# Pre-layernorm causal attention, then a gated feed-forward on 4-bit quantised operands

A Trainium2 kernel in raw Bass, and a series of changes to it. Each change is traced through the code, then its result is given.

At build time `make_plan` writes one list of steps, in which scores run ahead of probabilities and setup, feed-forward and transpose steps are paced in between by `between`. `share_banks` then gives every step of `SHARED_USERS` a PSUM bank, a use number and the number of drains that must precede it. Each engine walks the same list and issues its own part: TensorE fills PSUM, ScalarE and VectorE drain it, GpSimd clears buffers and shares the splitting and quantising work, and the sync engine moves data by DMA. Scores use a ring of three banks, probabilities another of three, bank 6 accumulates and bank 7 is shared. Order between and within engines comes from semaphore counts such as `shared_filled`, `shared_drained` and `den_done`, which are computed from the list.

## The inputs

The reference program's inputs, by name, type and shape:

~~~text
L0_attn_x: float32 [1, 2048, 128]
L0_attn_Wq: float32 [128, 128]
L0_attn_Wkv: float32 [256, 128]
L0_attn_Wo: float32 [128, 128]
L0_ffn_w_gate: float32 [352, 128]
L0_ffn_w_up: float32 [352, 128]
L0_ffn_w_down: float32 [128, 352]
~~~

## The kernel

This version passes the check below. Parts that the changes do not touch are left out, as marked.

~~~python
from contextlib import ExitStack
import concourse.bass as bass
from concourse import mybir
F32 = mybir.dt.float32
BF16 = mybir.dt.bfloat16
I32 = mybir.dt.int32
U32 = mybir.dt.uint32
ALU = mybir.AluOpType
ACT = mybir.ActivationFunctionType
AX_X = mybir.AxisListType.X
P = 128
N, D = 2048, 128
HEADS, DH = 16, 8
INNER = 352
CHUNK = 512
TILES = CHUNK // P
CHUNKS = N // CHUNK
QUAD = 4
QUADS = HEADS // QUAD
BLOCK = 16
XB = D // BLOCK
HB = INNER // BLOCK
LN_EPS = 1e-5
DEN_EPS = 1e-8
MASKED = -3.0e38
Q_PARTS = (0, 0, 1, 1, 0, 2)
K_PARTS = (0, 1, 0, 1, 2, 0)
MAX_ROW = DH * len(Q_PARTS)
SCORE_RING = 3
PROB_RING = 3
PROB_BANK = SCORE_RING
ACC_BANK = 6
SHARED_BANK = 7
P_RING = 14
GROUP = 2
GROUPS = TILES // GROUP
GW = GROUP * P
HALF = INNER // 2
MAX_WAIT = 8
OUT_WAIT = 3
SHARED_GAP = 2
URGENT = 4
SETUP_BY = 0.55
FFN_RATE = (1.0, 0.52, 0.52, 0.52)
Q_BUFS = 3
PV_LAG = 2
MARGIN = 4096
EXPONENT = 0x7F800000
ROUND_BASE = 1.5 * 2.0 ** 22
TIE_DOWN = 1.0 - 2.0 ** -22
W_ROWS = 88
W_TILES = 2 * INNER // W_ROWS
W_JOBS = W_TILES // 2
Q_STEPS = 10
POOL_STEPS = (7, 8)
DOWN_TILES = ((0, 128), (128, 128), (256, 96))
def make_plan():
    units = [(c, g) for c in range(CHUNKS) for g in range(QUADS)]
    scores, score_end, cost = [], [], 0
    for u, (c, g) in enumerate(units):
        for t in range(TILES):
            for h in range(QUAD):
                for kg in range(c + 1):
                    w = CHUNK if kg < c else (t + 1) * P
                    cost += w
                    scores.append((("score", u, c, g, t, h, kg, w), cost))
        score_end.append(cost)
    probs, prob_start, pcost = [], [], 0
    for u, (c, g) in enumerate(units):
        prob_start.append(pcost)
        last = TILES * (c + 1)
        for kt in range(last):
            off = max(0, kt - TILES * c) * P
            pcost += QUAD * (CHUNK - off)
            probs.append((u, c, g, kt, off, kt == last - 1, pcost))
    prob_start.append(pcost)
    def score_target(p):
        for u in range(len(units)):
            if p < prob_start[u + 1]:
                a = score_end[u] + MARGIN
                b = (score_end[u + 1] if u + 1 < len(units) else score_end[u]) + MARGIN
                return a + (b - a) * (p - prob_start[u]) / (prob_start[u + 1] - prob_start[u])
        return cost + MARGIN
    setup = {c: [("ln_stats", c), ("ln_rstd", c)] + [("clear", c, g) for g in range(QUADS)] + [("ln_norm", c), ("x_T", c), ("proj_q", c), ("proj_k", c),
                 ("rest_1", c, 0), ("part_2", c, 0), ("part_3", c, 0), ("spread", c, 0),
                 ("rest_1", c, 1), ("part_2", c, 1), ("part_3", c, 1), ("spread", c, 1), ("proj_v", c)]
             for c in range(CHUNKS)}
    def quant(*jobs):
        return [("quant", job, i) for i in range(Q_STEPS) for job in jobs]
    weights = quant(("w", 0), ("w", 1)) + quant(("w", 2), ("w", 3)) + [("w_T", 0), ("w_T", 1)]
    weights += quant(("wd", 0), ("wd", 1)) + [("wd_T",)]
    def gate_up(c, t):
        return [("gate_up", c, t, 0), ("h_mul", c, t, 0), ("gate_up", c, t, 1), ("h_mul", c, t, 1)]
    def ffn(c):
        s = [(k, c, n) for k in ("attn_T", "out_proj", "f_stats", "f_rstd", "f_norm") for n in range(GROUPS)]
        s += quant(*[("x", c, n) for n in range(GROUPS)]) + [("f_T", c, n) for n in range(GROUPS)]
        for t in range(0, TILES, 2):
            s += gate_up(c, t) + gate_up(c, t + 1) + quant(("h", c, t), ("h", c, t + 1))
            s += [("h_T", c, t), ("down", c, t), ("h_T", c, t + 1), ("down", c, t + 1)]
        return s
    plan = []
    scores_at = [0, 0]
    later = []
    queues = {"setup": [], "ffn": []}
    credit = {"setup": 0.0, "ffn": 0.0}
    since_shared = [0]
    def place_scores(target):
        while scores_at[0] < len(scores) and scores_at[1] < target:
            step, total = scores[scores_at[0]]
            if step[3:7] == (0, 0, 0, 0) and step[2] > 0:
                place_all("setup")
            plan.append(step)
            scores_at[:] = scores_at[0] + 1, total
            if scores_at[0] == len(scores) or scores[scores_at[0]][0][1] != step[1]:
                plan.append(("max", *step[1:4]))
                later.append([MAX_WAIT, ("max_T", *step[1:4])])
    def place_all(name):
        plan.extend(queues[name])
        queues[name].clear()
    def between(rate):
        since_shared[0] += 1
        for e in later:
            e[0] -= 1
        ripe = [e for e in later if e[0] <= 0]
        for e in ripe:
            if e[1][0] not in SHARED_USERS or since_shared[0] >= SHARED_GAP or e[0] < -URGENT:
                later.remove(e)
                if e[1][0] == "ffn_starts":
                    queues["ffn"] += ffn(e[1][1])
                    continue
                plan.append(e[1])
                if e[1][0] in SHARED_USERS:
                    since_shared[0] = 0
                    return
        for name in ("setup", "ffn"):
            credit[name] = min(credit[name] + rate[name], 4)
            while queues[name] and credit[name] >= 1:
                if queues[name][0][0] in SHARED_USERS and since_shared[0] < SHARED_GAP:
                    break
                step = queues[name].pop(0)
                plan.append(step)
                credit[name] -= 1
                if step[0] in SHARED_USERS:
                    since_shared[0] = 0
                    break
    def place_pv():
        v = waiting.pop(0)
        plan.append(("pv", *v))
        if v[-1]:
            u, c, g = v[:3]
            plan.append(("acc", u, c, g))
            later.append([OUT_WAIT, ("out_T", u, c, g)])
            later.append([OUT_WAIT + 2, ("attn_norm", u, c, g)])
            if g == QUADS - 1 and c < CHUNKS - 1:
                later.append([OUT_WAIT + 4, ("ffn_starts", c)])
    plan += setup[0]
    waiting = []
    place_scores(score_target(0))
    for u, c, g, kt, off, is_last, end in probs:
        if kt == 0:
            if g == 0:
                if c == 0:
                    queues["ffn"] += weights
                rate = {"setup": 0, "ffn": FFN_RATE[c]}
                if c + 1 < CHUNKS:
                    queues["setup"] += setup[c + 1]
                    rate["setup"] = len(setup[c + 1]) / (SETUP_BY * QUADS * QUAD * TILES * (c + 1))
            for e in [e for e in later if e[1][0] == "max_T" and e[1][1] <= u]:
                later.remove(e)
                plan.append(e[1])
        start = score_target(end - QUAD * (CHUNK - off))
        for h in range(QUAD):
            plan.append(("prob", u, c, g, kt, off, h))
            place_scores(start + (score_target(end) - start) * (h + 1) / QUAD)
            if h == 1 and len(waiting) >= PV_LAG:
                place_pv()
            between(rate)
        waiting.append((u, c, g, kt, off, is_last))
    while waiting:
        place_pv()
    place_all("ffn")
    plan += [e[1] for e in later] + ffn(CHUNKS - 1)
    return plan
SHARED_USERS = {"x_T", "proj_q", "proj_k", "proj_v", "max_T", "out_T", "attn_T", "out_proj",
                "f_T", "gate_up", "h_T", "down", "w_T", "wd_T"}
DRAINED_BY = {"out_T": "attn_norm", "gate_up": "h_mul"}
def share_banks(steps):
    plan, use_of, drains, holder, moved = [], {}, [0] * 8, [None] * 8, set()
    early = None
    scores_left = sum(s[0] == "score" for s in steps)
    started, turn = False, 0
    for step in steps:
        if step in moved:
            continue
        if step[0] in SHARED_USERS:
            banks = (SHARED_BANK,) if started and scores_left else (SHARED_BANK, *range(SCORE_RING))
            turn += 1
            b = banks[turn % len(banks)]
            if holder[b]:
                moved.add(holder[b])
                plan.append(holder[b])
            holder[b] = (DRAINED_BY[step[0]], *step[1:]) if step[0] in DRAINED_BY else None
            use_of[step] = (len(use_of), b, drains[b])
            drains[b] += 1
        elif step[0] == "score":
            if not started:
                early = set(use_of), list(drains)
            started = True
            scores_left -= 1
        holder = [None if x == step else x for x in holder]
        plan.append(step)
    return plan, use_of, *early
def bass_preln_attention_fp4_ffn(nc, x, wq_t, wk_t, wv_t, wo_t, w_gate, w_up, w_down, out):
    plan, use_of, before_scores, early_drains = share_banks(make_plan())
    score_users = range(SCORE_RING)
    score_no = {s: i for i, s in enumerate(s for s in plan if s[0] == "score")}
    prob_no = {s[1:]: i for i, s in enumerate(s for s in plan if s[0] == "prob")}
    step_done, done_by = {}, {"vec": 0, "pool": 0}
    jobs = []
    for s in plan:
        if s[0] == "quant":
            job, i = s[1:]
            eng = "pool" if i in POOL_STEPS and job[0] in "xh" and job[1] < CHUNKS - 1 else "vec"
            done_by[eng] += 1
            step_done[job, i] = (eng, done_by[eng])
            if i == 0:
                jobs.append(job)
    pv_no = {s: i for i, s in enumerate(s for s in plan if s[0] == "pv")}
    last_score = {}
    for s, i in score_no.items():
        last_score[s[1]] = i + 1
    probs_until = {s[1]: i + 1 for s, i in prob_no.items()}
    last_pv = {s[1]: i + 1 for s, i in pv_no.items()}
    diag_no = {}
    for s in prob_no:
        _, c, _, kt, _, _ = s
        if kt >= TILES * c:
            diag_no[s] = len(diag_no) + 1
    max_T = {s[1]: s for s in plan if s[0] == "max_T"}
    out_T = {s[1]: s for s in plan if s[0] == "out_T"}
    pv_user = {}
    for s, n in pv_no.items():
        _, u, c, g, kt, off, _ = s
        for h in range(QUAD):
            pv_user[prob_no[(u, c, g, kt, off, h)]] = n
    with ExitStack() as ctx:
        def sb(name, shape, dt):
            return ctx.enter_context(nc.sbuf_tensor(name, shape, dt))
        def psum(name, shape, dt):
            return ctx.enter_context(nc.psum_tensor(name, shape, dt))
        def sem(name):
            return ctx.enter_context(nc.semaphore(name))
        QP = sb("QP", [P, 2, HEADS, CHUNK], BF16)
        KP = sb("KP", [P, HEADS, N], BF16)
        V1 = sb("V1", [P, N // P, HEADS, DH + 1], F32)
        probs = sb("probs", [P, P_RING, CHUNK], F32)
        x_sb = sb("x_sb", [P, 2, TILES, D], F32)
        wqk = sb("wqk", [P, 2, D], F32)
        wv = sb("wv", [P, D], F32)
        wo = sb("wo", [P, D], F32)
        wgu_in = sb("wgu_in", [W_ROWS, W_TILES, D], F32)
        wd_in = sb("wd_in", [P, INNER], F32)
        wgu_T = sb("wgu_T", [P, 2 * INNER], F32)
        wd_T = sb("wd_T", [P, len(DOWN_TILES), P], F32)
        ident = sb("ident", [P, P], F32)
        ident_b = sb("ident_b", [P, P], BF16)
        mask_b = sb("mask_b", [P, P], BF16)
        minus_half = sb("minus_half", [P, TILES], F32)
        stats = sb("stats", [P, TILES, 6], F32)
        mean_var = sb("mean_var", [P, TILES, 2], F32)
        var_eps = sb("var_eps", [P, TILES], F32)
        rstd = sb("rstd", [P, TILES], F32)
        xn = sb("xn", [P, TILES, D], F32)
        xn_T = sb("xn_T", [P, CHUNK], F32)
        qk_full = sb("qk_full", [P, 2, CHUNK], F32)
        qk_rest = sb("qk_rest", [P, 2, CHUNK], F32)
        parts = sb("parts", [P, 2, 3, CHUNK], BF16)
        part_max = sb("part_max", [P, 2, TILES, QUAD, CHUNKS], F32)
        neg_max = sb("neg_max", [P, 2, TILES, QUAD], F32)
        neg_rest = sb("neg_rest", [P, 2, TILES, QUAD], F32)
        neg_parts = sb("neg_parts", [P, 2, TILES, 3, QUAD], BF16)
        neg_row = sb("neg_row", [3 * QUAD, 2, CHUNK], BF16)
        acc_sb = sb("acc_sb", [P, CHUNK], F32)
        den = sb("den", [P, TILES, QUAD], F32)
        rden = sb("rden", [P, TILES, QUAD], F32)
        attn = sb("attn", [P, 2, TILES, D], F32)
        attn_T = sb("attn_T", [P, 2, GW], F32)
        x1 = sb("x1", [P, 2, GROUP, D], F32)
        f_stats = sb("f_stats", [P, 2, GROUP, 6], F32)
        f_mean_var = sb("f_mean_var", [P, 2, GROUP, 2], F32)
        f_var_eps = sb("f_var_eps", [P, 2, GROUP], F32)
        f_rstd = sb("f_rstd", [P, 2, GROUP], F32)
        fx = sb("fx", [P, 2, GW], F32)
        q_a = sb("q_a", [P, Q_BUFS, INNER], F32)
        q_m = sb("q_m", [P, Q_BUFS, INNER], F32)
        q_scale = sb("q_scale", [P, Q_BUFS, 3, HB], F32)
        fxq_T = sb("fxq_T", [P, 2, GW], F32)
        th = sb("th", [P, 2, INNER], F32)
        hg = sb("hg", [P, 2, INNER], F32)
        hq_T = sb("hq_T", [P, 2, len(DOWN_TILES), P], F32)
        y_sb = sb("y_sb", [P, 2, D], F32)
        ps = psum("ps", [P, 8, CHUNK], F32)
        x_loaded = [sem(f"x_loaded{b}") for b in range(2)]
        w_loaded = sem("w_loaded")
        wf_loaded = sem("wf_loaded")
        idents_ready = sem("idents_ready")
        ops_cleared = [sem(f"ops_cleared{op}") for op in range(2)]
        v_cleared = sem("v_cleared")
        pool_chain = sem("pool_chain")
        stats_done, means_done, rstd_done, xn_done = sem("stats_done"), sem("means_done"), sem("rstd_done"), sem("xn_done")
        shared_filled = sem("shared_filled")
        shared_drained = {b: sem(f"shared_drained{b}") for b in (*range(SCORE_RING), SHARED_BANK)}
        rest_done, part2_done, part3_done = sem("rest_done"), sem("part2_done"), sem("part3_done")
        qk_spread = sem("qk_spread")
        score_filled, score_reduced = sem("score_filled"), sem("score_reduced")
        neg_max_done, neg_parts_done, neg_spread = sem("neg_max_done"), sem("neg_parts_done"), sem("neg_spread")
        prob_filled, prob_done, diag_masked = sem("prob_filled"), sem("prob_done"), sem("diag_masked")
        acc_cleared = sem("acc_cleared")
        pv_done, acc_drained = sem("pv_done"), sem("acc_drained")
        den_done, rden_done = sem("den_done"), sem("rden_done")
        f_stats_done, f_means_done, f_rstd_done, f_norm_done = (
            sem("f_stats_done"), sem("f_means_done"), sem("f_rstd_done"), sem("f_norm_done"))
        quant_done = {"vec": sem("quant_done_vec"), "pool": sem("quant_done_pool")}
        tanh_done = sem("tanh_done")
        silu_done = sem("silu_done")
        y_stored = [sem(f"y_stored{b}") for b in range(2)]
        def filled(step):
            return use_of[step][0] + 1
        def wait_drained(eng, step):
            _, b, before = use_of[step]
            eng.wait_ge(shared_drained[b], before + 1)
        def wait_quant(eng, job, i=Q_STEPS - 1):
            by, n = step_done[job, i]
            eng.wait_ge(quant_done[by], n)
        def blocks(ap):
            return ap.rearrange("p (b k) -> p b k", k=BLOCK)
        def quant_views(job):
            if job[0] == "w":
                data, rows = wgu_in[:, 2 * job[1]:2 * job[1] + 2].rearrange("p r k -> p (r k)"), W_ROWS
            elif job[0] == "wd":
                data, rows = wd_in[:, job[1] * HALF:(job[1] + 1) * HALF], P
            elif job[0] == "x":
                data, rows = fx[:, job[2]], P
            else:
                data, rows = hg[:, job[2] % 2], P
            n, k = data.shape[-1], jobs.index(job) % Q_BUFS
            small = [q_scale[0:rows, k, j, 0:n // BLOCK] for j in range(3)]
            return data, q_a[0:rows, k, 0:n], q_m[0:rows, k, 0:n], small, rows, n // BLOCK
        x_view = x.rearrange("(c t p) d -> c p t d", t=TILES, p=P)
        out_view = out.rearrange("(c t p) d -> c t p d", t=TILES, p=P)
        def split(eng, unit, step):
            kind, c, op = step
            if kind == "rest_1":
                wait_drained(eng, ("proj_q" if op == 0 else "proj_k", c))
                if c > 0:
                    eng.wait_ge(part3_done, 2 * (c - 1) + op + 1)
                unit.tensor_tensor(qk_rest[:, op], qk_full[:, op], parts[:, op, 0], ALU.subtract).then_inc(rest_done, 1)
            else:
                eng.wait_ge(part2_done, 2 * c + op + 1)
                unit.tensor_tensor(parts[:, op, 2], qk_rest[:, op], parts[:, op, 1],
                                   ALU.subtract).then_inc(part3_done, 1)
        def quantise(eng, unit, job, i):
            data, a, m, (amax, scale, inv), rows, nb = quant_views(job)
            def per_block(ap):
                return ap.unsqueeze(2).broadcast_to([rows, nb, BLOCK])
            done = quant_done[step_done[job, i][0]]
            if i > 0:
                wait_quant(eng, job, i - 1)
            else:
                j = jobs.index(job)
                if j >= Q_BUFS:
                    wait_quant(eng, jobs[j - Q_BUFS])
                if job[0] in ("w", "wd"):
                    eng.wait_ge(wf_loaded, 48)
                elif job[0] == "x":
                    eng.wait_ge(f_norm_done, GROUP * (GROUPS * job[1] + job[2] + 1))
                else:
                    for half in range(2):
                        wait_drained(eng, ("gate_up", *job[1:], half))
            if i == 0:
                ins = unit.tensor_reduce(amax, blocks(data), AX_X, ALU.max, apply_absolute_value=True)
            elif i == 1:
# ... lines 383 to 395 left out
            elif i == 8:
                ins = unit.tensor_tensor(a, a, m, ALU.subtract)
            else:
                ins = unit.tensor_tensor(blocks(data), blocks(a), per_block(scale), ALU.mult)
            ins.then_inc(done, 1)
        block = ctx.enter_context(nc.Block())
        @block.sync
        def _(sp):
# ... lines 404 to 412 left out
            stored = 0
            for step in plan:
                if step[0] == "ln_stats" and step[1] > 0:
                    c = step[1]
                    sp.wait_ge(xn_done, TILES * c)
                    sp.dma_start(x_sb[:, 0], x_view[c]).then_inc(x_loaded[0], 16)
                elif step[0] == "attn_T" and step[2] == 0:
                    c = step[1]
                    if c > 0:
# ... lines 422 to 424 left out
                elif step[0] == "spread":
                    _, c, op = step
                    sp.wait_ge(part3_done, 2 * c + op + 1)
                    sp.wait_ge(ops_cleared[op], QUADS * (c + 1))
                    dst, which = ((QP[:, c % 2], Q_PARTS), (KP[:, :, c * CHUNK:(c + 1) * CHUNK], K_PARTS))[op]
                    for r, part in enumerate(which):
                        sp.dma_start(dst[DH * r:DH * r + DH, :, :], parts[:, op, part, :]).then_inc(qk_spread, 16)
                elif step[0] == "max_T":
                    _, u, c, g = step
                    wait_drained(sp, step)
# ... lines 435 to 443 left out
        SPREADS = 16 * (len(Q_PARTS) + len(K_PARTS))
        @block.gpsimd
        def _(pool):
            chain = [0]
            def link(ins):
                chain[0] += 1
                ins.then_inc(pool_chain, 1)
                return chain[0]
            def clear(c, g):
                heads = slice(g * QUAD, (g + 1) * QUAD)
                if c >= 2:
                    pool.wait_ge(prob_filled, probs_until[c - 2])
                nc.gpsimd.memset(QP[:, c % 2, heads].bitcast(U32), 0).then_inc(ops_cleared[0], 1)
                nc.gpsimd.memset(KP[:, heads, c * CHUNK:(c + 1) * CHUNK].bitcast(U32),
                                 0x3F803F80).then_inc(ops_cleared[1], 1)
                nc.gpsimd.memset(V1[:, c * TILES + g, :, DH:DH + 1], 1.0).then_inc(v_cleared, 1)
# ... lines 460 to 469 left out
            nc.gpsimd.tensor_copy(ident_b[:], ident[:]).then_inc(idents_ready, 1)
            for step in plan:
                kind = step[0]
                if kind == "ln_rstd":
# ... lines 474 to 490 left out
                elif kind == "clear":
                    clear(step[1], step[2])
                elif kind in ("rest_1", "part_3") and step[1] > 0:
                    split(pool, nc.gpsimd, step)
                elif kind == "quant" and step_done[step[1:]][0] == "pool":
                    quantise(pool, nc.gpsimd, *step[1:])
                elif kind == "max":
# ... lines 498 to 500 left out
                    if u >= 2:
                        pool.wait_ge(shared_filled, filled(max_T[u - 2]))
                    n = link(nc.gpsimd.tensor_copy(neg_parts[:, b, :, 0, :], neg_max[:, b]))
                    pool.wait_ge(pool_chain, n)
# ... lines 505 to 508 left out
                    nc.gpsimd.tensor_tensor(neg_parts[:, b, :, 2, :], neg_rest[:, b], neg_parts[:, b, :, 1, :],
                                            ALU.subtract).then_inc(neg_parts_done, 1)
                elif kind == "prob" and step[4] >= TILES * step[2]:
                    _, u, c, g, kt, off, h = step
                    i = prob_no[step[1:]]
# ... lines 514 to 518 left out
        def _(act):
            for step in plan:
                kind = step[0]
                if kind == "prob":
# ... lines 523 to 529 left out
                elif kind == "acc":
                    _, u, c, g = step
                    act.wait_ge(pv_done, last_pv[u])
                    if u > 0:
                        act.wait_ge(shared_filled, filled(out_T[u - 1]))
                    nc.scalar.copy(acc_sb[:], ps[:, ACC_BANK]).then_inc(acc_drained, 1)
                elif kind in ("x_T", "proj_q", "proj_k", "proj_v", "max_T", "attn_T", "f_T", "h_T", "w_T", "wd_T"):
                    _, b, _ = use_of[step]
                    src = ps[:, b, :]
# ... lines 539 to 543 left out
                    elif kind in ("proj_q", "proj_k"):
                        c, op = step[1], int(kind == "proj_k")
                        if c > 0:
                            act.wait_ge(qk_spread, SPREADS * c)
                        scale = DH ** -0.5 if op == 0 else 1.0
                        nc.scalar.activation(qk_full[:, op], src, ACT.Copy, scale=scale)
                        last = nc.scalar.activation(parts[:, op, 0], src, ACT.Copy, scale=scale)
                    elif kind == "proj_v":
                        c = step[1]
                        last = nc.scalar.copy(V1[:, c * TILES:(c + 1) * TILES, :, 0:DH],
                                              src.rearrange("p (t h d) -> p t h d", t=TILES, d=DH))
                    elif kind == "max_T":
                        u = step[1]
                        if u >= 2:
# ... lines 558 to 569 left out
                    elif kind == "h_T":
                        _, c, t = step
                        before = ("down", c, t - 2) if t >= 2 else ("down", c - 1, t + 2)
                        if before in use_of:
                            act.wait_ge(shared_filled, filled(before))
# ... lines 575 to 596 left out
        def _(vec):
            nc.vector.memset(ps[:, ACC_BANK], 0.0).then_inc(acc_cleared, 1)
            stored = 0
            for step in plan:
                kind = step[0]
                if kind == "score":
# ... lines 603 to 622 left out
                elif kind == "ln_norm":
# ... lines 624 to 627 left out
                    for t in range(TILES):
                        nc.vector.tensor_scalar(xn[:, t], x_sb[:, 0, t], mean_var[:, t, 0:1], rstd[:, t:t + 1],
                                                ALU.subtract, ALU.mult).then_inc(xn_done, 1)
                elif kind in ("rest_1", "part_3") and step[1] == 0:
                    split(vec, nc.vector, step)
                elif kind == "attn_norm":
                    _, u, c, g = step
                    tr = ("out_T", u, c, g)
                    _, b, _ = use_of[tr]
                    vec.wait_ge(shared_filled, filled(tr))
# ... lines 638 to 641 left out
                    vec.wait_ge(rden_done, u + 1)
                    if g == 0 and c >= 2:
                        vec.wait_ge(shared_filled, filled(("attn_T", c - 2, GROUPS - 1)))
                    nc.vector.tensor_tensor(
# ... lines 646 to 667 left out
                elif kind == "f_norm":
# ... lines 669 to 673 left out
                    for t in range(GROUP):
                        nc.vector.tensor_scalar(fx[:, k % 2, t * D:(t + 1) * D], x1[:, k % 2, t],
                                                f_mean_var[:, k % 2, t, 0:1], f_rstd[:, k % 2, t:t + 1],
                                                ALU.subtract, ALU.mult).then_inc(f_norm_done, 1)
                elif kind == "quant" and step_done[step[1:]][0] == "vec":
                    quantise(vec, nc.vector, *step[1:])
                elif kind == "h_mul":
# ... lines 681 to 689 left out
                    if n >= 2:
                        last = ("h_T", c, t - 2) if t >= 2 else ("h_T", c - 1, t + 2)
                        vec.wait_ge(shared_filled, filled(last))
                    nc.vector.scalar_tensor_tensor(out=hg[:, n % 2, half], in0=th[:, n % 2, half], scalar=0.5,
# ... lines 694 to 705 left out
        def _(pe):
            def take(step):
                _, b, before = use_of[step]
                if before:
                    pe.wait_ge(shared_drained[b], before)
                if b in score_users and step not in before_scores:
                    pe.wait_ge(score_reduced, len(score_no))
                return b
            pe.wait_ge(idents_ready, 2)
            for step in plan:
                kind = step[0]
                if kind == "score":
                    _, u, c, g, t, h, kg, w = step
                    i = score_no[step]
                    head, slot = g * QUAD + h, i % SCORE_RING
                    if g == 0 and t == 0 and h == 0 and kg == 0:
                        pe.wait_ge(qk_spread, SPREADS * (c + 1))
                    if i >= SCORE_RING:
# ... lines 724 to 732 left out
                elif kind == "prob":
                    _, u, c, g, kt, off, h = step
                    i = prob_no[step[1:]]
                    head, slot = g * QUAD + h, PROB_BANK + i % PROB_RING
                    if kt == 0 and h == 0:
                        pe.wait_ge(neg_spread, 16 * (u + 1))
                    if i >= PROB_RING:
# ... lines 740 to 742 left out
                elif kind == "pv":
# ... lines 744 to 748 left out
                    if kt == 0:
                        if g == 0:
                            wait_drained(pe, ("proj_v", c))
                            pe.wait_ge(v_cleared, QUADS * (c + 1))
                        if u == 0:
                            pe.wait_ge(acc_cleared, 1)
                        else:
                            pe.wait_ge(acc_drained, u)
                    for h in range(QUAD):
# ... lines 758 to 762 left out
                elif kind in SHARED_USERS:
# ... lines 764 to 775 left out
                    elif kind == "proj_v":
                        for t in range(TILES):
                            mm = pe.matmul(bank[:, t * P:(t + 1) * P], xn_T[:, t * P:(t + 1) * P], wv[:],
                                           start=True, stop=True)
                    elif kind == "max_T":
                        u = step[1]
                        pe.wait_ge(neg_parts_done, u + 1)
                        rows = ps[0:3 * QUAD, b].bitcast(BF16)
                        for t in range(TILES):
                            mm = pe.transpose(rows[:, t * P:(t + 1) * P],
                                              neg_parts[:, u % 2, t].rearrange("p a h -> p (a h)"), ident_b[:])
                    elif kind == "out_T":
                        pe.wait_ge(acc_drained, step[1] + 1)
                        for t in range(TILES):
                            mm = pe.transpose(bank[:, t * P:(t + 1) * P], acc_sb[:, t * P:(t + 1) * P], ident[:])
                    elif kind == "attn_T":
                        _, c, n = step
                        for g in range(QUADS):
                            wait_drained(pe, out_T[c * QUADS + g])
                        for t in range(GROUP):
                            mm = pe.transpose(bank[:, t * P:(t + 1) * P], attn[:, c % 2, GROUP * n + t], ident[:])
# ... lines 797 to 847 left out
def kernel(L0_attn_x, L0_attn_Wq, L0_attn_Wkv, L0_attn_Wo, L0_ffn_w_gate, L0_ffn_w_up, L0_ffn_w_down):
# ... lines 849 to 852 left out
    def by_input(w):
        return np.ascontiguousarray(np.asarray(w).T)
    def dims_first(w):
        return np.ascontiguousarray(np.asarray(w).reshape(HEADS, DH, D).transpose(2, 1, 0).reshape(D, D))
# ... lines 857 to 868 left out
    args = [nc.dram_tensor(n, a.shape, mb.dt.from_np(a.dtype), kind="ExternalInput").ap() for n, a in arrays.items()]
    out = nc.dram_tensor("out", (N, D), mb.dt.float32, kind="ExternalOutput").ap()
# ... lines 871 to 874 left out
~~~

## The check

Each version is built for the chip and then run in the instruction-level simulator with its race detector on. The run must end, and the outputs must be finite and agree with the reference within bounds. A version can fail by a data race (a PSUM bank conflict among them), a semaphore race, a deadlock, NaN or inf, wrong values, a read of memory that it has not written, or a refusal by the build. The simulator fills memory that was never written with NaN and refuses most reads of bytes that still belong to an earlier tile.

## Change 1, to the kernel above

This one passes the check and is taken as given; some later changes start from it.

~~~diff
--- before.py
+++ after.py
@@ -165,7 +165,7 @@
                 if c + 1 < CHUNKS:
                     queues["setup"] += setup[c + 1]
                     rate["setup"] = len(setup[c + 1]) / (SETUP_BY * QUADS * QUAD * TILES * (c + 1))
-            for e in [e for e in later if e[1][0] == "max_T" and e[1][1] <= u]:
+            for e in [e for e in later if e[1][0] == "max_T" and e[1][1] == u]:
                 later.remove(e)
                 plan.append(e[1])
         start = score_target(end - QUAD * (CHUNK - off))
~~~

## Change 2, on top of change 1

~~~diff
--- before.py
+++ after.py
@@ -38,10 +38,10 @@
 HALF = INNER // 2
 MAX_WAIT = 8
 OUT_WAIT = 3
-SHARED_GAP = 2
-URGENT = 4
-SETUP_BY = 0.55
-FFN_RATE = (1.0, 0.52, 0.52, 0.52)
+SHARED_GAP = 3
+URGENT = 6
+SETUP_BY = 0.7
+FFN_RATE = (1.0, 0.52, 0.65, 0.57)
 Q_BUFS = 3
 PV_LAG = 2
 MARGIN = 4096
@@ -129,6 +129,10 @@
                     queues["ffn"] += ffn(e[1][1])
                     continue
                 plan.append(e[1])
+                if e[1][0] == "out_T":
+                    later.append([2, ("attn_norm", *e[1][1:])])
+                    if e[1][3] == QUADS - 1:
+                        later.append([4, ("ffn_starts", e[1][2])])
                 if e[1][0] in SHARED_USERS:
                     since_shared[0] = 0
                     return
@@ -179,7 +183,9 @@
     while waiting:
         place_pv()
     place_all("ffn")
-    plan += [e[1] for e in later] + ffn(CHUNKS - 1)
+    for _, step in later:
+        plan += [step, ("attn_norm", *step[1:])] if step[0] == "out_T" else [step]
+    plan += ffn(CHUNKS - 1)
     return plan
 SHARED_USERS = {"x_T", "proj_q", "proj_k", "proj_v", "max_T", "out_T", "attn_T", "out_proj",
                 "f_T", "gate_up", "h_T", "down", "w_T", "wd_T"}
~~~

The change retunes the pacing constants and appends `attn_norm` and `ffn_starts` to `later` when `out_T` is placed, with `attn_norm` also following each leftover `out_T` at the end. Two things are to be checked: whether `plan` holds exactly one `attn_norm` per unit, so that `shared_drained` matches the counts of `share_banks`, and whether `ffn(c)` enters `plan` exactly once per chunk.

`place_pv` still appends `[OUT_WAIT + 2, ("attn_norm", u, c, g)]`, and `between` appends a second entry for the same unit. Unit 0's `out_T` enters `later` at call 22 of `between`. `proj_q` of chunk 1 goes at call 23 and unit 2's `max_T`, ahead in `later`, at 26, so a gap of 3 holds `out_T` until 29. The first `attn_norm`, which no gap holds, goes at 27, the second at 31, and `proj_k` at 32. Neither copy is in `moved`, so `plan` keeps both.

Bank 7 has seven uses before `proj_k`, so `take` waits for 7. The first copy waits for `out_T` and gives the seventh drain, which releases `proj_k`. The second copy's `shared_filled` wait has already passed, so its reads of bank 7 are unordered with that write. The Trainium skill's PSUM page calls such a pair a collision, with wrong data.

`ffn_starts` is doubled too, so `ffn(0)` would be queued twice, but only after unit 3's `out_T`.

Verdict: it fails with a data race.

Result: the version failed with a data race.

~~~text
PsumBankConflict: PSUM bank conflict (core 0): DVE READ(ps) and the earlier PE WRITE(ps) both use PSUM bank 7, partitions 0-31, and nothing orders them: the earlier instruction is PE instruction #212 and engine DVE is only synchronized with PE instructions through #204. Two engines may not access one 2048-byte PSUM bank within the same 32-partition quadrant at the same time, reads included and whether or not their bytes overlap (here partitions 0-127 on PE and 0-127 on DVE): the bank is one single-ported RAM per partition and the hardware does not arbitrate. On trn2 the NEFF runs to completion and NRT reports TRAINIUM_NC_ERROR_TYPE_PSUM_COLLISION (NRT_EXEC_COMPLETED_WITH_ERR, code 1004), a colliding read can return corrupted data and a colliding Activation or DVE write is mostly dropped; measured for every pairing of a PE write, an Activation read or write and a DVE read or write in one block, clean across quadrants and across banks. Order the two with a semaphore wait, or put them on different banks. (neuron-cc's scheduler fences such pairs, in a pass concourse does not run; Tile serializes the accesses to each PSUM bank.)
[cut]
~~~

## Change 3, on top of change 1

~~~diff
--- before.py
+++ after.py
@@ -38,10 +38,10 @@
 HALF = INNER // 2
 MAX_WAIT = 8
 OUT_WAIT = 3
-SHARED_GAP = 2
-URGENT = 4
-SETUP_BY = 0.55
-FFN_RATE = (1.0, 0.52, 0.52, 0.52)
+SHARED_GAP = 3
+URGENT = 6
+SETUP_BY = 0.7
+FFN_RATE = (1.0, 0.52, 0.65, 0.57)
 Q_BUFS = 3
 PV_LAG = 2
 MARGIN = 4096
@@ -129,6 +129,10 @@
                     queues["ffn"] += ffn(e[1][1])
                     continue
                 plan.append(e[1])
+                if e[1][0] == "out_T":
+                    later.append([2, ("attn_norm", *e[1][1:])])
+                    if e[1][3] == QUADS - 1:
+                        later.append([4, ("ffn_starts", e[1][2])])
                 if e[1][0] in SHARED_USERS:
                     since_shared[0] = 0
                     return
@@ -150,9 +154,6 @@
             u, c, g = v[:3]
             plan.append(("acc", u, c, g))
             later.append([OUT_WAIT, ("out_T", u, c, g)])
-            later.append([OUT_WAIT + 2, ("attn_norm", u, c, g)])
-            if g == QUADS - 1 and c < CHUNKS - 1:
-                later.append([OUT_WAIT + 4, ("ffn_starts", c)])
     plan += setup[0]
     waiting = []
     place_scores(score_target(0))
@@ -179,7 +180,9 @@
     while waiting:
         place_pv()
     place_all("ffn")
-    plan += [e[1] for e in later] + ffn(CHUNKS - 1)
+    for _, step in later:
+        plan += [step, ("attn_norm", *step[1:])] if step[0] == "out_T" else [step]
+    plan += ffn(CHUNKS - 1)
     return plan
 SHARED_USERS = {"x_T", "proj_q", "proj_k", "proj_v", "max_T", "out_T", "attn_T", "out_proj",
                 "f_T", "gate_up", "h_T", "down", "w_T", "wd_T"}
~~~

The change retunes the pacing constants and moves the scheduling of `attn_norm` and `ffn_starts` from `place_pv` to the point where `out_T` is placed, with a matching final loop. Two things are to be checked: whether `ffn(c)` enters `plan` exactly once per chunk, `CHUNKS - 1` included, and whether each `out_T` precedes in `plan` the next unit's `acc`, which waits for it through `shared_filled`.

`between` removes an `out_T` from `later` once, so its new branch runs at most once per unit. With `PV_LAG` 2, the last `pv` of units 3, 7 and 11 is placed at `kt` 1 of the next unit, with many calls left, so each `ffn_starts` ripens in the loop and `place_all("ffn")` empties the queue. Unit 15's last two `pv` steps are placed after the loop. No `between` follows, so its `out_T` and `attn_norm` come from the final loop, and `ffn(3)` comes from `plan += ffn(CHUNKS - 1)` alone.

`out_T` of unit u-1 enters `later` at `kt` 1 of unit u, and `acc` of unit u is placed at `kt` 1 of unit u+1, or after the loop for unit 15. The shortest distance is 16 calls, in chunk 0. After ten calls the count is -7, below `-URGENT`, so the gap no longer holds it. Only unit u+1's `max_T` can stand ahead: unit u's was flushed, and 4096 past `score_end[u+1]` does not finish a unit of at least 5120. `out_T` goes within eleven calls, before `acc`.

Verdict: it passes the check.

Result: the version passed the check.

## Change 4, to the kernel above

~~~diff
--- before.py
+++ after.py
@@ -179,7 +179,9 @@
     while waiting:
         place_pv()
     place_all("ffn")
-    plan += [e[1] for e in later] + ffn(CHUNKS - 1)
+    for _, step in later:
+        plan += [step, ("attn_norm", *step[1:])] if step[0] == "out_T" else [step]
+    plan += ffn(CHUNKS - 1)
     return plan
 SHARED_USERS = {"x_T", "proj_q", "proj_k", "proj_v", "max_T", "out_T", "attn_T", "out_proj",
                 "f_T", "gate_up", "h_T", "down", "w_T", "wd_T"}
~~~

The change replaces the final flush of `later` with a loop that places an `attn_norm` directly after each remaining `out_T` and every other remaining entry as it stands. Two things are to be checked: whether `plan` holds exactly one `attn_norm` for each unit, and whether `shared_drained` of the bank rises once per use, as `take` and `wait_drained` count it during `ffn(CHUNKS - 1)`.

After the last probability two `pv` steps of unit 15 are in `waiting`. Placing the second appends `out_T` and `attn_norm` to `later`, and no `between` call follows. The new loop turns the `out_T` entry into `out_T` and `attn_norm`, then meets the `attn_norm` entry and places it through `else [step]`. In `share_banks` the first copy clears `holder`, unit 15's step is not in `moved`, and the second stays: 17 copies for 16 units.

An `attn_norm` writes `den` and reads it back behind one rise of `den_done` per unit, the scheme of `vec.wait_ge(rden_done, u + 1)`. The first copy makes the count 16. The second rewrites `den`, and its read needs 16, already reached, so nothing orders it behind that write. The Trainium skill's page "VectorE: DVE Perf Modes" says that issue order alone does not make such a read safe.

This `out_T` is shared use 117, and `117 % 4` is 1, the index of bank 0. Its drain count rises twice against one in `drains`, so the bank's next user, `("out_proj", 3, 1)`, passes `take` one copy early. That lies in `ffn(3)`, behind the `den` read.

Verdict: it fails with a data race.

Result: the version failed with a data race.

~~~text
RaceCondition: Single-core race (core 0)
READ(den) without proper synchronization with prior op WRITE(den) which is DVE instruction #1064, but this READ is only synchronized with DVE instructions through #1062.
Prior Instruction I-5531 : DVE TensorScalarPtr wait:S[shared_filled]>=117 out=[dt.float32@den_set:[[16, 128], [1, 16]]] in=[dt.float32@ps_set+8:[[4096, 128], [32, 16]], 0.00000001] op0=AluOpType.add reverse0=False op1=AluOpType.bypass reverse1=False apply_transpose=False is_tensor_scalar_addr=False is_scalar_tensor_tensor=False is_tensor_tensor_scan=False negate_second_output=False  update:S[den_done]++1
Current Instruction I-5533 : DVE Reciprocal wait:S[den_done]>=16 out=[dt.float32@rden_set:[[16, 128], [1, 16]]] in=[dt.float32@den_set:[[16, 128], [1, 16]]]  update:S[rden_done]++1
~~~
